# A change to a kernel

A Trainium2 kernel in Tile. Each change is traced through the code before it is run; then its result is given, and at the end why.

## The inputs

From the reference program:

~~~python
kernel_name = 'mk_sandwich_d1_jaxref_r4_19b08c'
~~~

The reference program's inputs, by name, type and shape:

~~~text
L0_attn_x: float32 [1, 2048, 512]
L0_attn_Wq: float32 [512, 512]
L0_attn_Wk: float32 [512, 512]
L0_attn_Wv: float32 [512, 512]
L0_attn_Wo: float32 [512, 512]
L0_attn_Wbeta: float32 [512, 16]
L0_attn_ln_w: float32 [16, 32]
L0_attn_ln_b: float32 [16, 32]
L0_attn_Wg1: float32 [512, 32]
L0_attn_Wg2: float32 [32, 512]
L0_attn_norm_w: float32 [512]
L0_ffn_gate_w: float32 [512, 1536]
L0_ffn_up_w: float32 [512, 1536]
L0_ffn_down_w: float32 [1536, 512]
L0_ffn_gate_scale: float32 [1536]
L0_ffn_up_scale: float32 [1536]
L0_ffn_down_scale: float32 [512]
~~~

## The kernel

This version passes the check below. Parts that the changes do not touch are left out, as marked.

~~~python
from contextlib import ExitStack
import numpy as np
import concourse.bass as bass
import concourse.tile as tile
from concourse import mybir
from concourse._compat import with_exitstack
F32 = mybir.dt.float32
F32R = mybir.dt.float32r
I32 = mybir.dt.int32
AF = mybir.ActivationFunctionType
ALU = mybir.AluOpType
AX = mybir.AxisListType
P = 128
T = 2048
D = 512
NH, DH, CH = 16, 32, 16
NF = 12
NB = T // P
NC = P // CH
NHALF = 4
FB = 512
_CONST = [("ident", 128), ("causal", 128), ("bsel", 16)]
_PARAM = [
    ("lw", 64), ("lb", 64), ("lwt", 4), ("lbt", 4), ("nwt", 4), ("gs", NF), ("us", NF), ("ds", D),
]
SW = 33
def _columns(spec):
    at, out = 0, {}
    for name, n in spec:
        out[name] = (at, at + n)
        at += n
    return out, at
def _constants():
    r = np.arange(P)
    v = {}
    v["ident"] = r[:, None] == r[None, :]
    v["causal"] = r[:, None] <= r[None, :]
    v["bsel"] = r[:, None] == 32 + np.arange(NH)[None, :]
    return np.concatenate([np.asarray(v[n], np.float32).reshape(P, w) for n, w in _CONST], axis=1)
HOP, SIDE_HOP, LOAD = 0.12, 0.5, 3.5
HB, TAIL, SKEW = 5, 4, 2
R_W = 1.0
R_PRE, R_SCO, R_POST = 0.0, 0.2, 1.4
class Event:
    def __init__(self):
        self.at = None
    def set(self, at):
        self.at = at
class Slots:
    def __init__(self, n):
        self.free = [0.0] * n
    def put(self, at):
        self.free.append(at)
class Sched:
    SLACK = {"PE": 0.3, "DVE": 0.3, "ACT": 0.35, "POOL": 0.0, "SP": 0.0}
    def __init__(self):
        self.engine = {"PE": 0.0, "DVE": 0.0, "ACT": 0.0, "POOL": 0.0, "SP": 0.0}
        self.tasks = []
        self.table = None
        self.now = 0.0
    def add(self, gen, rank, chain=False):
        task = dict(gen=gen, rank=rank, ready=self.now, last=None, chain=chain, need=None)
        self.tasks.append(task)
        self._advance(task, None)
    def _advance(self, task, value):
        try:
            task["req"] = task["gen"].send(value)
        except StopIteration:
            self.tasks.remove(task)
    def _settle(self):
        again = True
        while again:
            again = False
            for task in sorted(self.tasks, key=lambda t: t["rank"]):
                kind = task["req"][0]
                if kind == "wait" and task["req"][1].at is not None:
                    task["ready"] = max(task["ready"], task["req"][1].at)
                    task["last"] = None
# ... lines 79 to 88 left out
                elif kind == "take" and len(task["req"][1].free) >= task["req"][2]:
# ... lines 90 to 94 left out
                    again = True
    def _us(self, task):
        us, table = task["req"][2], task["req"][5]
        return us + (1.28 if table not in (None, self.table) else 0.0)
    def _start(self, task):
        eng = task["req"][1]
        hop = 0.0 if task["last"] in (None, eng) else HOP if task["chain"] else SIDE_HOP
        return max(self.engine[eng], task["ready"] + hop)
    def run(self):
        while True:
# ... lines 105 to 117 left out
            for eng in self.engine:
                mine = [(self._start(t), t) for t in ops if t["req"][1] == eng]
                fit = [
                    (s, t) for s, t in mine
                    if t["chain"] or eng not in need or s + self._us(t) <= need[eng] + self.SLACK[eng]
                ]
                if not fit:
                    continue
                first = min(s for s, _ in fit)
                s, t = min(((s, t) for s, t in fit if s <= first + 1e-9), key=lambda x: x[1]["rank"])
                if best is None or s < best[0]:
# ... lines 129 to 133 left out
            self.now = max(self.now, s)
            t["ready"] = s + dur + t["req"][4]
            t["last"] = eng
            self._advance(t, t["ready"])
def op(eng, us, need=None, late=0.0, table=None):
    return ("op", eng, us, need, late, table)
# ... lines 140 to 156 left out
):
    nc = tc.nc
    PSUM = bass.MemoryType.PSUM
    tt, ts, stt = nc.vector.tensor_tensor, nc.vector.tensor_scalar, nc.vector.scalar_tensor_tensor
    gtt, act, dma = nc.gpsimd.tensor_tensor, nc.scalar.activation, nc.sync.dma_start
    const = ctx.enter_context(tc.tile_pool(name="const", bufs=1))
    small = ctx.enter_context(tc.tile_pool(name="small", bufs=4))
    dram = ctx.enter_context(tc.tile_pool(name="dram", bufs=1, space=bass.MemoryType.DRAM))
    def rsqrt_parts(src, shape, scale, eps, pool, tag):
        yield op("DVE", 0.6)
        xs = pool.tile(shape, F32, tag=tag + "x", name=tag + "x")
        ts(xs, src, scale, eps, ALU.mult, ALU.add)
        yi = pool.tile(shape, I32, tag=tag + "i", name=tag + "i")
        ts(yi, xs.bitcast(I32), 1, None, ALU.logical_shift_right)
        ts(yi, yi, -1.0, 1597463007.0, ALU.mult, ALU.add)
        y = yi.bitcast(F32)
        for n in range(3):
            yield op("DVE", 0.6)
            t = pool.tile(shape, F32, tag=tag + "t", name=tag + "t")
            tt(t, xs, y, ALU.mult)
            stt(t, t, -0.5, y, ALU.mult, ALU.mult)
            z = pool.tile(shape, F32, tag=tag + f"y{n % 2}", name=tag + f"y{n}")
            stt(z, t, 1.5, y, ALU.add, ALU.mult)
            y = z
        return y
    eps5 = const.tile([P, 1], F32, tag="eps5", name="eps5")
    nc.vector.memset(eps5, 1e-5)
    eps6 = const.tile([P, 1], F32, tag="eps6", name="eps6")
    nc.vector.memset(eps6, 1e-6)
    xa = const.tile([P, NB, D], F32, tag="xa", name="xa")
# ... lines 187 to 191 left out
    cs = const.tile([P, cn], F32, tag="cs", name="cs")
    nc.scalar.dma_start(cs, cst)
    ps = const.tile([P, pn], F32, tag="ps", name="ps")
    nc.gpsimd.dma_start(ps, prm)
    def C(name):
        return cs[:, ccol[name][0] : ccol[name][1]]
    def V(name):
        return ps[:, pcol[name][0] : pcol[name][1]]
    ident, causal, bsel = C("ident"), C("causal"), C("bsel")
    nwt, gsc, usc, dsc = V("nwt"), V("gs"), V("us"), V("ds")
    w8d = [dram.tile([P, 3, D], F32, tag=f"w8d{f}", name=f"w8d{f}") for f in range(NF)]
    EARLY = 4
    keep = ctx.enter_context(tc.tile_pool(name="keep", bufs=1))
    p_gen = ctx.enter_context(tc.tile_pool(name="p_gen", bufs=5, space=PSUM))
    w8 = [keep.tile([P, 3, D], F32R, tag=f"w8_{f}", name=f"w8_{f}") if 3 <= f < EARLY else None for f in range(NF)]
    with ExitStack() as st1:
        st_p = ExitStack()
        w1 = st1.enter_context(tc.tile_pool(name="w1", bufs=1))
        b2 = st1.enter_context(tc.tile_pool(name="b2", bufs=2))
        b1 = st1.enter_context(tc.tile_pool(name="b1", bufs=1))
        sc = st1.enter_context(tc.tile_pool(name="sc", bufs=2))
        state = st1.enter_context(tc.tile_pool(name="state", bufs=3))
        p_kh = st_p.enter_context(tc.tile_pool(name="p_kh", bufs=1, space=PSUM))
        p_up = st_p.enter_context(tc.tile_pool(name="p_up", bufs=1, space=PSUM))
        def load_w(src, name, pool=keep):
            t = pool.tile([P, 4, D], F32, tag=name, name=name)
            dma(t, src.rearrange("(k p) n -> p k n", p=P))
            return t
        wk_s = load_w(wk, "wk_s")
        wv_s = load_w(wv, "wv_s")
        wgb_s = w1.tile([P, 4, 64], F32, tag="wgb_s", name="wgb_s")
        nc.scalar.dma_start(wgb_s, wgb[:, 0:64].rearrange("(k p) n -> p k n", p=P))
        wg2_s = w1.tile([64, D], F32, tag="wg2_s", name="wg2_s")
# ... lines 225 to 230 left out
        lwb = w1.tile([P, D], F32, tag="lwb", name="lwb")
        lbb = w1.tile([P, D], F32, tag="lbb", name="lbb")
# ... lines 233 to 239 left out
        kbs, krs, rows, zs = [], [], [], []
        lw3 = V("lw").rearrange("p (r e) -> p r e", r=2)
        for n in range(2):
            t = keep.tile([P, NC, 4, 64], F32, tag=f"kb{n}", name=f"kb{n}")
            nc.gpsimd.memset(t, 0.0)
            kbs.append(t)
            t = keep.tile([P, NHALF, 2, P], F32, tag=f"kr{n}", name=f"kr{n}")
            nc.gpsimd.memset(t, 0.0)
            krs.append(t)
            t = w1.tile([P, NHALF, 2, 8, SW], F32, tag=f"row{n}", name=f"row{n}")
            nc.vector.memset(t, 0.0)
            nc.vector.memset(t[:, :, :, 6, DH], 1e-6)
            for i in range(NHALF):
                nc.vector.memset(t[:, i, :, 0, :], 1.0 / DH)
                tt(t[:, i, :, 1, 0:DH], lw3, lw3, ALU.mult)
            rows.append(t)
            t = w1.tile([P, NHALF, 6, 2], F32, tag=f"z{n}", name=f"z{n}")
            nc.vector.memset(t, -float(DH))
            zs.append(t)
        nums = p_kh.tile([P, D], F32, tag="kh", name="kh")
        kh = nums[:, 0 : 2 * DH].rearrange("p (r e) -> p r e", r=2)
        ups = p_up.tile([P, 2, D], F32, tag="up", name="up")
        up = ups[:, :, 0 : 2 * DH]
        sched = Sched()
        gen, tables = Slots(5), Slots(1)
        ready = [Event() for _ in range(NB)]
        half_in = [Event() for _ in range(2 * NB)]
        half_out = [Event() for _ in range(2 * NB)]
        begun = [Event() for _ in range(NB)]
        vb_out = [Event() for _ in range(NB)]
        at_in = [Event() for _ in range(NB)]
        at_out = [Event() for _ in range(NB)]
        done = [Event() for _ in range(NB)]
        chain_end = Event()
        rounded = [Event() for _ in range(NF)]
        made = [Event() for _ in range(NB)]
        front = [Event() for _ in range(NB)]
        kr_in = [Event() for _ in range(2 * NB)]
        data = [{n: Event() for n in ("last_ot", "stored", "scored", "beta", "qt_in")} for _ in range(NB)]
        kc_d = [dram.tile([P, D], F32, tag=f"kc_d{n}", name=f"kc_d{n}") for n in range(2)]
        tg_d = [dram.tile([P, NH, SW], F32, tag=f"tg_d{n}", name=f"tg_d{n}") for n in range(2)]
        vb_d = [dram.tile([P, D], F32, tag=f"vb_d{n}", name=f"vb_d{n}") for n in range(2)]
        heads = [P, NH, DH]
        def by_head(ap):
            return ap.rearrange("p (h e) -> p h e", e=DH)
        def over(ap):
            return ap.unsqueeze(2).to_broadcast(heads)
        def head_rsqrt(src, scale, tag, newton=False):
            yield op("ACT", 0.65)
            sq = b2.tile([P, D], F32, tag="sq", name="sq")
            act(sq, src, AF.Square)
            yield op("DVE", 0.73)
            ss = small.tile([P, NH], F32, tag=tag + "s", name="ss")
            nc.vector.tensor_reduce(ss, by_head(sq), AX.X, ALU.add)
            if newton:
                return (yield from rsqrt_parts(ss, [P, NH], scale, 1e-6, small, tag + "n"))
            yield ("take", tables, 1)
            end = yield op("ACT", 0.3, table="sqrt")
            z = small.tile([P, NH], F32, tag=tag + "z", name="z")
            act(z, ss, AF.Sqrt, bias=eps6, scale=scale)
            tables.put(end)
            yield op("DVE", 0.28)
            r = small.tile([P, NH], F32, tag=tag + "r", name="r")
            nc.vector.reciprocal(r, z)
            return r
        def norm_row(src, tag, newton=False):
            yield op("DVE", 0.73)
            st = small.tile([P, 6], F32, tag=tag + "st", name="st")
            nc.vector.bn_stats(st, src)
            yield op("DVE", 0.18)
            mv = small.tile([P, 2], F32, tag=tag + "mv", name="mv")
            nc.vector.bn_aggr(mv, st)
            if newton:
                r = yield from rsqrt_parts(mv[:, 1:2], [P, 1], 1.0, 1e-5, small, tag + "n")
            else:
                yield ("take", tables, 1)
                end = yield op("ACT", 0.3, table="sqrt")
                z = small.tile([P, 1], F32, tag=tag + "z", name="z")
                act(z, mv[:, 1:2], AF.Sqrt, bias=eps5)
                tables.put(end)
                yield op("DVE", 0.4)
                r = small.tile([P, 1], F32, tag=tag + "r", name="r")
                nc.vector.reciprocal(r, z)
            nb = small.tile([P, 1], F32, tag=tag + "nb", name="nb")
            stt(nb, mv[:, 0:1], -1.0, r, ALU.mult, ALU.mult)
            return r, nb
        def turned(src, dst):
            yield ("take", gen, 1)
            yield op("PE", 0.6)
            pt = p_gen.tile([P, 4, P], F32, tag="gen", name="pt")
            for k in range(4):
                nc.tensor.transpose(pt[:, k, :], src[:, k * P : (k + 1) * P], ident)
            if dst is not None:
                end = yield op("ACT", 0.65)
                nc.scalar.copy(dst, pt)
                gen.put(end)
            return pt
        def product(lhs, rhs, name):
            yield ("take", gen, 1)
            pp = None
            for k in range(4):
                yield op("PE", 1.0)
                if pp is None:
                    pp = p_gen.tile([P, D], F32, tag="gen", name=name)
                nc.tensor.matmul(pp, lhsT=lhs[:, k, :], rhs=rhs[:, k, :], start=(k == 0), stop=(k == 3))
            return pp
        def pre(b):
            d = data[b]
            if b >= 2:
                yield ("wait", front[b - 2])
            r, nb = yield from norm_row(xa[:, b, :], "x")
            if b >= 1:
                yield ("wait", front[b - 1])
# ... lines 353 to 355 left out
            xn = b1.tile([P, D], F32, tag="xn", name="xn")
            act(xn, xa[:, b, :], AF.Identity, bias=nb, scale=r)
            xt = b2.tile([P, 4, P], F32, tag="xt", name="xt")
            yield from turned(xn, xt)
            d["xt"] = xt
            got_k = Event()
            sched.add(pre_sig(b, xt), rank=b + R_PRE + 0.1)
            sched.add(pre_v(b, xt, got_k), rank=b + R_PRE + 0.05)
            pk = yield from product(xt, wk_s, "pk")
            end = yield op("ACT", 0.65)
            kn = b2.tile([P, D], F32, tag="kn", name="kn")
# ... lines 367 to 379 left out
            if b >= 2:
                yield ("wait", begun[b - 1])
                yield ("wait", at_in[b - 2])
            pt = yield from turned(kn, None)
            yield op("ACT", 0.65)
            kt = b2.tile([P, 4, P], F32, tag="kt", name="kt")
            nc.scalar.copy(kt, pt)
            d["kt"] = kt
            for h in range(4):
                end = yield op("ACT", 0.6)
                sl = slice(32 * h, 32 * h + 32)
                nc.scalar.copy(
                    kbs[b % 2][sl, :, :, h * CH : (h + 1) * CH].rearrange("p n g c -> p g n c"),
                    pt[sl].rearrange("p g (n c) -> p g n c", c=CH),
                )
            gen.put(end)
            ready[b].set(end)
            yield ("wait", d["stored"])
            yield ("wait", d["scored"])
            made[b].set(end)
        def load_kr(b, half, stored):
            yield ("wait", stored)
            if b == 0 and half == 1:
                yield ("wait", data[b]["stored"])
            n = 2 * b + half
            if n >= 2:
                yield ("wait", half_out[n - 2])
            src = kc_d[b % 2].rearrange("(c n i) (r q e) -> q n c (i r) e", c=CH, n=2, r=2, q=8)
            dst = krs[n % 2].rearrange("p i r k -> p (i r) k")
            for q in range(8):
                t = yield op("SP", 0.6)
                sl, at = slice(CH * q, CH * q + CH), 32 * (q % 4)
                dma(dst[sl, :, at : at + DH], src[q, half])
            kr_in[n].set(t + LOAD)
        def pre_v(b, xt, got_k):
            d = data[b]
            pv = yield from product(xt, wv_s, "pv")
            if b:
                yield ("wait", data[b - 1]["stored"])
            end = yield op("ACT", 0.65)
            u = b1.tile([P, D], F32, tag="u", name="u")
# ... lines 421 to 430 left out
            m = small.tile([P, NH], F32, tag="tm", name="tm")
# ... lines 432 to 435 left out
            tg = b1.tile([P, NH, SW], F32, tag="tg", name="tg")
# ... lines 437 to 445 left out
            for half in range(2):
                sched.add(load_rows(b, half), rank=b + R_PRE - 1)
        def load_rows(b, half):
            n = 2 * b + half
            if n >= 2:
                yield ("wait", half_out[n - 2])
            row = rows[n % 2]
            t = yield op("SP", 0.6)
            src = tg_d[b % 2].rearrange("(n c i) (r q) e -> n q (c i r) e", c=CH, n=2, r=2)
            dma(row.rearrange("p i r s e -> p (i r) s e")[:, :, 2, :], src[half])
            yield ("at", t + LOAD)
            t = yield op("ACT", 0.25)
            nc.scalar.copy(zs[n % 2][:, :, 4, :], row[:, :, :, 2, DH])
            half_in[n].set(t)
        def pre_sig(b, xt):
# ... lines 461 to 463 left out
            for k in range(4):
                yield op("PE", 0.28)
                if pg is None:
                    pg = p_gen.tile([P, P], F32, tag="gen", name="pg")
                nc.tensor.matmul(pg[0:64, :], lhsT=wgb_s[:, k, :], rhs=xt[:, k, :], start=(k == 0), stop=(k == 3))
            end = yield op("ACT", 0.3)
            gb = b1.tile([64, P], F32, tag="gb", name="gb")
            nc.scalar.copy(gb, pg[0:64, :])
            gen.put(end)
            if b >= 1:
                yield ("wait", data[b - 1]["scored"])
            if b >= 3:
                yield ("wait", done[b - 3])
            yield ("take", gen, 3)
            yield op("PE", 0.28)
            pb = p_gen.tile([P, NH], F32, tag="gen", name="pb")
            nc.tensor.matmul(pb, lhsT=gb, rhs=bsel[0:64, :], start=True, stop=True)
            yield op("PE", 1.0)
            pgt = p_gen.tile([P, D], F32, tag="gen", name="pgt")
            nc.tensor.matmul(pgt, lhsT=gb, rhs=wg2_s, start=True, stop=True)
            pq = None
            for k in range(4):
                yield op("PE", 1.0)
                if pq is None:
                    pq = p_gen.tile([P, D], F32, tag="gen", name="pq")
                nc.tensor.matmul(pq, lhsT=xt[:, k, :], rhs=wq_s[:, k, :], start=(k == 0), stop=(k == 3))
            front[b].set(sched.now)
            sb = b2.tile([P, NH], F32, tag="sb", name="sb")
            sg = b2.tile([P, D], F32, tag="sg", name="sg", bufs=3)
            sq = b1.tile([P, D], F32, tag="sgq", name="sgq")
            yield ("take", tables, 1)
            yield ("rank", -5)
            yield op("ACT", 0.65, table="sig")
            act(sg, pgt, AF.Sigmoid)
            end = yield op("ACT", 0.3, table="sig")
            act(sb, pb, AF.Sigmoid)
            gen.put(end)
            gen.put(end)
            end = yield op("ACT", 0.65 + 1.5, table="sig")
            act(sq, pq, AF.Sigmoid)
            end -= 1.5
            act(small.tile([P, 1], F32, tag="back", name="back"), eps6, AF.Sqrt)
# ... lines 506 to 511 left out
            q = b2.tile([P, D], F32, tag="q", name="q", bufs=3)
            tt(q, pq, sq, ALU.mult)
            gen.put(end)
            qt = b2.tile([P, 4, P], F32, tag="qt", name="qt", bufs=3)
# ... lines 516 to 522 left out
        def scores(b):
            d = data[b]
            yield ("wait", ready[b])
            yield ("wait", d["qt_in"])
            if b:
                yield ("wait", at_out[b - 1])
            at = b1.tile([P, NH, P], F32, tag="at", name="at")
            yield ("take", gen, 4)
            pa = []
            for g in range(4):
                yield op("PE", 0.5)
                for h in range(4):
                    sl = slice(32 * h, 32 * h + 32)
                    if g == 0:
                        pa.append(p_gen.tile([P, 4, P], F32, tag="gen", name="pa"))
# ... lines 538 to 547 left out
        def mask(b, view, h):
            t = yield op("POOL", 1.35)
            gtt(view, view, causal.unsqueeze(1).to_broadcast([P, 4, P]), ALU.mult)
            if h == 3:
                at_in[b].set(t)
        def post(b):
# ... lines 554 to 561 left out
            vbt = b1.tile([P, D], F32, tag="vbt", name="vbt")
# ... lines 563 to 565 left out
            for g in range(4):
                yield op("PE", 0.4)
                if qh is None:
                    qh = p_gen.tile([P, 4, P], F32, tag="gen", name="qh")
# ... lines 570 to 584 left out
            oh = b2.tile([P, 4, P], F32, tag="oh", name="oh", bufs=1)
            nc.scalar.copy(oh, qh)
            gen.put(end)
            pt = yield from turned(oh.rearrange("p g t -> p (g t)"), None)
            pt = pt.rearrange("p g e -> p (g e)")
            r = yield from head_rsqrt(pt, 1.0 / DH, "q", b == NB - 1)
            end = yield op("DVE", 0.75)
            o = b2.tile([P, D], F32, tag="o", name="o")
            tt(by_head(o), by_head(pt), over(r), ALU.mult)
            gen.put(end)
            yield op("POOL", 1.35)
            gtt(o, o, lwb, ALU.mult)
            yield op("POOL", 1.35)
# ... lines 598 to 605 left out
            ot = b1.tile([P, 4, P], F32, tag="ot", name="ot")
            yield from turned(o, ot)
            po = yield from product(ot, wo_s, "po")
            if b + 1 < NB:
                data[b + 1]["last_ot"].set(0.0)
            r, nb = yield from norm_row(po, "y", b == NB - 1)
            if b:
                yield ("wait", done[b - 1])
            end = yield op("ACT", 0.65)
            y = b1.tile([P, D], F32, tag="y", name="y")
# ... lines 616 to 618 left out
            gtt(xa[:, b, :], xa[:, b, :], y, ALU.add)
            done[b].set(end)
        steps = [
            ("PE", 0.45), ("DVE", 0.4), ("DVE", 0.33), ("DVE", 0.47), ("ACT", 0.28, "sqrt"),
            ("DVE", 0.2), ("DVE", 0.2), ("DVE", 0.2), ("ACT", 0.8),
            ("DVE", 0.2), ("DVE", 0.2), ("DVE", 0.2), ("DVE", 0.33), ("DVE", 0.26), ("DVE", 0.23),
            ("PE", 0.66), ("DVE", 0.31),
        ]
        def chain_ops():
            out = []
            for n, (eng, us, *table) in enumerate(steps):
                need, t, last = {}, (0.0 if eng == "ACT" else us), eng
                for m in range(1, len(steps) + 1):
                    e, u, *_ = steps[(n + m) % len(steps)]
                    if e != last:
                        t += HOP
                    need.setdefault(e, t)
                    if not (e == "ACT"):
                        t += u
                    last = e
                need.pop(eng, None)
                out.append(op(eng, us, need, table=table[0] if table else None))
            return out
        def chain():
            ops = chain_ops()
            S = state.tile([P, 4, DH], F32, tag="S0", name="S0")
            nc.vector.memset(S, 0.0)
            full = [P, 2, DH]
            for b in range(NB):
                yield ("wait", ready[b])
                if b >= 2:
                    yield ("wait", at_out[b - 2])
                for i in range(NC):
                    n, ii = 2 * b + i // NHALF, i % NHALF
                    kb, kr, row, z = kbs[b % 2], krs[n % 2], rows[n % 2][:, ii], zs[n % 2][:, ii]
                    step = iter(ops)
                    t = yield next(step)
                    if i == 0:
                        begun[b].set(t)
                        data[b]["S"] = S
                    for g in range(4):
                        half = slice(64 * (g % 2), 64 * (g % 2) + 64)
                        nc.tensor.matmul(kh[half, g // 2, :], lhsT=kb[:, i, g, :], rhs=S[:, g, :], start=True, stop=True)
                    if ii == 0:
                        yield ("wait", half_in[n])
                    yield next(step)
                    tt(
                        row[:, :, 3:6, 0:DH], kh.unsqueeze(2).to_broadcast([P, 2, 3, DH]), row[:, :, 0:3, 0:DH],
                        ALU.mult,
                    )
                    yield next(step)
                    tt(
                        row[:, :, 6:8, 0:DH], kh.unsqueeze(2).to_broadcast([P, 2, 2, DH]), row[:, :, 3:5, 0:DH],
                        ALU.mult,
                    )
                    t0 = yield next(step)
                    nc.vector.tensor_reduce(z[:, 0:4, :].rearrange("p s r -> p r s"), row[:, :, 4:8, :], AX.X, ALU.add)
                    t1 = yield next(step)
                    sk = small.tile([P, 2, 2], F32, tag="sk", name="sk")
                    act(sk[:, 0, :], z[:, 2, :], AF.Sqrt)
                    yield ("at", t0)
                    yield next(step)
                    iv, y = nums[:, 64:66], nums[:, 66:74].rearrange("p (s r) -> p s r", r=2)
                    nc.vector.reciprocal(iv, z[:, 2, :])
                    yield next(step)
                    tt(y, z[:, 1:5, :], iv.unsqueeze(1).to_broadcast([P, 4, 2]), ALU.mult)
                    t2 = yield next(step)
                    k1 = small.tile([P, 2, 2], F32, tag="k1", name="k1")
# ... lines 687 to 693 left out
                    k2 = small.tile([P, 2], F32, tag="k2", name="k2")
                    tt(k2, y[:, 0, :], sk[:, 0, :], ALU.mult)
                    yield next(step)
                    stt(sk[:, 1, :], y[:, 2, :], -1.0, k2, ALU.mult, ALU.subtract)
                    yield next(step)
                    kk = nums[:, 74:78].rearrange("p (s r) -> p s r", r=2)
                    tt(kk, sk, y[:, 3:4, :].to_broadcast([P, 2, 2]), ALU.mult)
                    t4 = yield next(step)
                    m = sc.tile([P, 2, 2, DH], F32, tag="m", name="m")
                    tt(
                        m, row[:, :, 2:4, 0:DH],
                        kk.rearrange("p s r -> p r s").unsqueeze(3).to_broadcast([P, 2, 2, DH]), ALU.mult,
                    )
                    yield ("at", max(t3 + HOP, t4))
                    yield next(step)
                    tt(u, m[:, :, 0, :], u, ALU.add)
                    yield next(step)
                    vb = sc.tile([P, 2, DH], F32, tag="vb", name="vb", bufs=3)
                    tt(vb, m[:, :, 1, :], u, ALU.add)
                    sched.add(give(b, i, vb), rank=-4)
                    if ii == 0:
                        yield ("wait", kr_in[n])
                    t = yield next(step)
                    for r in range(2):
                        for j in range(2):
                            half = slice(64 * j, 64 * j + 64)
                            nc.tensor.matmul(
                                up[:, j, r * DH : r * DH + DH], lhsT=kr[half, ii, r, :], rhs=vb[half, r, :],
                                start=True, stop=True,
                            )
                    if ii == NHALF - 1:
                        half_out[n].set(t)
                    yield next(step)
                    S2 = state.tile([P, 4, DH], F32, tag="S0" if i == NC - 1 else "S", name="S")
                    tt(
                        S2.rearrange("p (r j) e -> p r j e", r=2), S.rearrange("p (r j) e -> p r j e", r=2),
                        up.rearrange("p j (r e) -> p r j e", r=2), ALU.add,
                    )
                    S = S2
            st_p.close()
            more["p_gu"] = ctx.enter_context(tc.tile_pool(name="p_gu", bufs=3, space=PSUM))
            chain_end.set(sched.engine["DVE"])
        def give(b, i, vb):
            yield op("SP", 0.6, late=2.5)
            dst = vb_d[b % 2].rearrange("(n c) (r q e) -> n q c r e", c=CH, r=2, q=8)
            dma(dst[i], vb)
            if i == NC - 1:
                vb_out[b].set(sched.engine["SP"] + LOAD - 1.0)
        rawp = st1.enter_context(tc.tile_pool(name="raw", bufs=2))
        rnd = st1.enter_context(tc.tile_pool(name="rnd", bufs=2))
        def weights():
            yield ("wait", begun[0])
            for f in range(NF):
                cols = slice(f * P, (f + 1) * P)
                yield ("rank", 1.3 * f + R_W)
                for part in range(3):
                    yield op("SP", 0.5, late=LOAD + 1.0)
                    raw = rawp.tile([P, D], F32, tag="raw", name=f"raw{f}_{part}")
# ... lines 752 to 757 left out
                    m = rnd.tile([P, D], F32, tag="m", name="m")
# ... lines 759 to 771 left out
                    w = rnd.tile([P, D], F32R, tag="w", name="w", bufs=1)
# ... lines 773 to 776 left out
        NT, NX = FB // P, T // FB
        more = {}
        YB = 5
# ... lines 780 to 785 left out
        def ffn_load(f):
            yield ("wait", rounded[f])
            if f < 3:
                for ev in (ready[NB - 1], front[NB - 1], data[NB - 1]["stored"]):
                    yield ("wait", ev)
                t = keep.tile([P, 4, D], F32R, tag=("wk_s", "wv_s", "wq_s")[f], name=f"w8_{f}")
                w8[f] = t[:, 0:3, :]
            elif f >= EARLY:
                w8[f] = more["w8p"].tile([P, 3, D], F32R, tag=f"w8_{f}", name=f"w8_{f}")
            end = yield op("SP", 0.6, late=LOAD + 1.0)
            dma(w8[f].bitcast(F32), w8d[f])
            w_in[f].set(end)
        def ffn_pre(tb):
# ... lines 799 to 804 left out
            st = small.tile([P, NT, 6], F32, tag="st2", name="st2", bufs=2)
            mv = small.tile([P, NT, 2], F32, tag="mv2", name="mv2", bufs=2)
# ... lines 807 to 811 left out
            if tb % 2 == 0:
                xh = keep.tile([P, 4, FB], F32R, tag="kb0", name=f"xh_{tb}")
                xl = keep.tile([P, 4, FB], F32R, tag="kb1", name=f"xl_{tb}")
            else:
                xh = more["fb"].tile([P, 4, FB], F32R, tag="xh", name=f"xh_{tb}")
                xl = more["fb"].tile([P, 4, FB], F32R, tag="xl", name=f"xl_{tb}")
            xs[tb] = (xh, xl)
            for s in range(NT):
                yield op("DVE", 0.57)
                xn = more["tmp"].tile([P, D], F32, tag="xn", name="xn2")
# ... lines 822 to 824 left out
                pt = p_gen.tile([P, 4, P], F32, tag="gen", name="pt2")
# ... lines 826 to 834 left out
        def ffn(tb, lo, hi):
            yield ("wait", x_in[tb])
            xh, xl = xs[tb]
            for f in range(lo, hi):
                yield ("wait", w_in[f])
                w, both = w8[f], []
                for half in range(2):
                    yield ("take", gus, 1)
                    pp = None
                    for k in range(4):
                        end = yield op("PE", 0.46)
                        if pp is None:
                            pp = more["p_gu"].tile([P, FB], F32, tag="gu", name="gu")
# ... lines 848 to 866 left out
        def ffn_down(tb, slices):
            if slices[0] == 0:
                yield ("take", gen, NT)
                accs[tb] = [p_gen.tile([P, D], F32, tag="gen", name=f"acc{tb}_{s}") for s in range(NT)]
# ... lines 871 to 886 left out
        def ffn_h(tb, f, pg, pu):
# ... lines 888 to 890 left out
            sg = more["tmp"].tile([P, FB], F32, tag=more["sg"][f % len(more["sg"])], name="sg")
# ... lines 892 to 902 left out
            h = pool.tile([P, 2, FB], F32R, tag=tags[f % len(tags)], name="h")
# ... lines 904 to 909 left out
        def ffn_out(tb, some):
            last, n = tb == NX - 1, len(some)
            st = more["small"].tile([P, n, 6], F32, tag=f"st3{n}", name="st3")
            mv = more["small"].tile([P, n, 2], F32, tag=f"mv3{n}", name="mv3")
            ys = []
            for i, s in enumerate(some):
                yield ("take", yb, 1)
                end = yield op("DVE", 0.75)
                y = more["ft"].tile([P, D], F32, tag="y", name="y", bufs=YB)
# ... lines 919 to 924 left out
            if last:
                yield ("take", tables, 1)
                end = yield op("ACT", 0.3, table="sqrt")
                z = more["small"].tile([P, n], F32, tag="z3", name="z3")
# ... lines 929 to 931 left out
                r = more["small"].tile([P, n], F32, tag="r3", name="r3")
# ... lines 933 to 935 left out
            nb = more["small"].tile([P, n], F32, tag="nb3", name="nb3")
# ... lines 937 to 963 left out
    more["w8p"] = ctx.enter_context(tc.tile_pool(name="w8", bufs=1))
    more["fb"] = ctx.enter_context(tc.tile_pool(name="fb", bufs=1))
    more["ft"] = more["tmp"] = ctx.enter_context(tc.tile_pool(name="ft", bufs=2))
    more["small"] = ctx.enter_context(tc.tile_pool(name="small2", bufs=4))
    hp = ctx.enter_context(tc.tile_pool(name="hp", bufs=HB))
# ... lines 969 to 978 left out
def kernel(**inputs):
# ... lines 980 to 982 left out
    def rows_jhc(v):
        v = v.reshape(2, 2, 4, 1, DH).transpose(1, 2, 3, 0, 4)
        return np.broadcast_to(v, (2, 4, CH, 2, DH)).reshape(P, 2 * DH)
    def rows_hd(v):
        return v.reshape(4, P).T
# ... lines 988 to 1021 left out
    for name, v in ins.items():
        v = np.ascontiguousarray(v)
        arrays[f"in_{name}_dram"] = v
        args.append(
            nc.dram_tensor(f"in_{name}_dram", v.shape, mybir.dt.from_np(v.dtype), kind="ExternalInput").ap()
        )
    args.append(nc.dram_tensor("out_0_dram", (1, T, D), F32, kind="ExternalOutput").ap())
# ... lines 1029 to 1033 left out
~~~

## The check

Each version is built for the chip and then run in the instruction-level simulator with its race detector on. The run must end, and the outputs must be finite and agree with the reference within bounds. A version can fail by a data race, a semaphore race, a deadlock, NaN or inf, wrong values, a read of memory that it has not written, or a refusal by the build. The simulator fills memory that was never written with NaN and refuses most reads of bytes that still belong to an earlier tile. Tile gives a tile its slot at its first write; tiles of one tag take their slots in the order in which the code first writes them, while other ready work may be reordered; a deadlock over slots is found when the kernel is built. The race detector takes semaphore waits and drains, with what follows from them, as order. Queue order serves between TensorE's matmuls and transposes, except in the row-tile case below; on another engine it does not order a compute instruction's write after an earlier compute instruction's read, whatever the distance. It also counts as data races, when nothing orders them, two engines on one PSUM bank and 32-partition quadrant, reads included; two matmuls from different row tiles of one tiling mode into one bank and quadrant; and two Pool instructions in which different Q7 cores both read or both write the same 16 partitions, the cores being counted from each operand's start partition. A wait on an engine's compute instruction covers its earlier compute instructions. Most reads of SBUF or PSUM bytes last written under another tensor's name are refused, padding included.

## Change 1, to the kernel above

~~~diff
--- before.py
+++ after.py
@@ -40,7 +40,8 @@
 HOP, SIDE_HOP, LOAD = 0.12, 0.5, 3.5
 HB, TAIL, SKEW = 5, 4, 2
 R_W = 1.0
-R_PRE, R_SCO, R_POST = 0.0, 0.2, 1.4
+OVER = 3.0
+R_PRE, R_SCO, R_POST = 0.0, 0.2, 1.9
 class Event:
     def __init__(self):
         self.at = None
@@ -119,7 +120,7 @@
                 mine = [(self._start(t), t) for t in ops if t["req"][1] == eng]
                 fit = [
                     (s, t) for s, t in mine
-                    if t["chain"] or eng not in need or s + self._us(t) <= need[eng] + self.SLACK[eng]
+                    if t["chain"] or eng not in need or s + self._us(t) <= need[eng] + self.SLACK[eng] + t["req"][6]
                 ]
                 if not fit:
                     continue
@@ -135,8 +136,8 @@
             t["ready"] = s + dur + t["req"][4]
             t["last"] = eng
             self._advance(t, t["ready"])
-def op(eng, us, need=None, late=0.0, table=None):
-    return ("op", eng, us, need, late, table)
+def op(eng, us, need=None, late=0.0, table=None, over=0.0):
+    return ("op", eng, us, need, late, table, over)
 @with_exitstack
 def kernel_body(
     ctx: ExitStack,
@@ -256,12 +257,15 @@
             t = w1.tile([P, NHALF, 6, 2], F32, tag=f"z{n}", name=f"z{n}")
             nc.vector.memset(t, -float(DH))
             zs.append(t)
+        grams = [None, None]
         nums = p_kh.tile([P, D], F32, tag="kh", name="kh")
         kh = nums[:, 0 : 2 * DH].rearrange("p (r e) -> p r e", r=2)
+        iv, y = nums[:, 64:66], nums[:, 66:74].rearrange("p (s r) -> p s r", r=2)
+        kk = nums[:, 74:78].rearrange("p (s r) -> p s r", r=2)
         ups = p_up.tile([P, 2, D], F32, tag="up", name="up")
         up = ups[:, :, 0 : 2 * DH]
         sched = Sched()
-        gen, tables = Slots(5), Slots(1)
+        gen, tables, sqs, os_ = Slots(5), Slots(1), Slots(1), Slots(1)
         ready = [Event() for _ in range(NB)]
         half_in = [Event() for _ in range(2 * NB)]
         half_out = [Event() for _ in range(2 * NB)]
@@ -274,6 +278,9 @@
         rounded = [Event() for _ in range(NF)]
         made = [Event() for _ in range(NB)]
         front = [Event() for _ in range(NB)]
+        gram_in = [Event() for _ in range(2 * NB)]
+        gram_out = [Event() for _ in range(2 * NB)]
+        turned_x = [Event() for _ in range(NB)]
         kr_in = [Event() for _ in range(2 * NB)]
         data = [{n: Event() for n in ("last_ot", "stored", "scored", "beta", "qt_in")} for _ in range(NB)]
         kc_d = [dram.tile([P, D], F32, tag=f"kc_d{n}", name=f"kc_d{n}") for n in range(2)]
@@ -285,12 +292,14 @@
         def over(ap):
             return ap.unsqueeze(2).to_broadcast(heads)
         def head_rsqrt(src, scale, tag, newton=False):
+            yield ("take", sqs, 1)
             yield op("ACT", 0.65)
-            sq = b2.tile([P, D], F32, tag="sq", name="sq")
+            sq = b1.tile([P, D], F32, tag="sq", name="sq")
             act(sq, src, AF.Square)
-            yield op("DVE", 0.73)
+            end = yield op("DVE", 0.73)
             ss = small.tile([P, NH], F32, tag=tag + "s", name="ss")
             nc.vector.tensor_reduce(ss, by_head(sq), AX.X, ALU.add)
+            sqs.put(end)
             if newton:
                 return (yield from rsqrt_parts(ss, [P, NH], scale, 1e-6, small, tag + "n"))
             yield ("take", tables, 1)
@@ -338,7 +347,7 @@
             yield ("take", gen, 1)
             pp = None
             for k in range(4):
-                yield op("PE", 1.0)
+                yield op("PE", 0.88)
                 if pp is None:
                     pp = p_gen.tile([P, D], F32, tag="gen", name=name)
                 nc.tensor.matmul(pp, lhsT=lhs[:, k, :], rhs=rhs[:, k, :], start=(k == 0), stop=(k == 3))
@@ -349,7 +358,7 @@
                 yield ("wait", front[b - 2])
             r, nb = yield from norm_row(xa[:, b, :], "x")
             if b >= 1:
-                yield ("wait", front[b - 1])
+                yield ("wait", turned_x[b - 1])
             if b >= 2:
                 yield ("wait", made[b - 2])
             yield op("ACT", 0.65)
@@ -357,6 +366,7 @@
             act(xn, xa[:, b, :], AF.Identity, bias=nb, scale=r)
             xt = b2.tile([P, 4, P], F32, tag="xt", name="xt")
             yield from turned(xn, xt)
+            turned_x[b].set(0.0)
             d["xt"] = xt
             got_k = Event()
             sched.add(pre_sig(b, xt), rank=b + R_PRE + 0.1)
@@ -381,22 +391,50 @@
                 yield ("wait", begun[b - 1])
                 yield ("wait", at_in[b - 2])
             pt = yield from turned(kn, None)
-            yield op("ACT", 0.65)
+            end = yield op("ACT", 0.65)
             kt = b2.tile([P, 4, P], F32, tag="kt", name="kt")
             nc.scalar.copy(kt, pt)
+            gen.put(end)
             d["kt"] = kt
             for h in range(4):
-                end = yield op("ACT", 0.6)
+                end = yield op("POOL", 0.75)
                 sl = slice(32 * h, 32 * h + 32)
-                nc.scalar.copy(
+                nc.gpsimd.tensor_copy(
                     kbs[b % 2][sl, :, :, h * CH : (h + 1) * CH].rearrange("p n g c -> p g n c"),
-                    pt[sl].rearrange("p g (n c) -> p g n c", c=CH),
+                    kt[sl].rearrange("p g (n c) -> p g n c", c=CH),
                 )
-            gen.put(end)
             ready[b].set(end)
+            for half in range(2):
+                sched.add(gram(b, half), rank=b + R_PRE - 1)
             yield ("wait", d["stored"])
             yield ("wait", d["scored"])
             made[b].set(end)
+        def gram(b, half):
+            n = 2 * b + half
+            if n >= 2:
+                yield ("wait", gram_out[n - 2])
+            yield ("take", gen, 1)
+            pr = None
+            for i in range(NHALF * half, NHALF * half + NHALF):
+                if b == 0 and i == 0:
+                    continue
+                yield op("PE", 0.45)
+                if pr is None:
+                    pr = p_gen.tile([P, NHALF, 2, 64], F32, tag="gen", name="pr")
+                last = kbs[b % 2][:, i - 1] if i else kbs[(b - 1) % 2][:, NC - 1]
+                for g in range(4):
+                    at = slice(64 * (g % 2), 64 * (g % 2) + 64)
+                    nc.tensor.matmul(
+                        pr[at, i % NHALF, g // 2, :], lhsT=last[:, g, :], rhs=kbs[b % 2][:, i, g, :],
+                        start=True, stop=True,
+                    )
+            end = yield op("ACT", 0.65)
+            first = 1 if n == 0 else 0
+            t = b2.tile([P, NHALF, 2, 64], F32, tag="gram", name="gram")
+            nc.scalar.copy(t[:, first:], pr[:, first:])
+            gen.put(end)
+            grams[n % 2] = t
+            gram_in[n].set(end)
         def load_kr(b, half, stored):
             yield ("wait", stored)
             if b == 0 and half == 1:
@@ -478,12 +516,12 @@
             yield op("PE", 0.28)
             pb = p_gen.tile([P, NH], F32, tag="gen", name="pb")
             nc.tensor.matmul(pb, lhsT=gb, rhs=bsel[0:64, :], start=True, stop=True)
-            yield op("PE", 1.0)
+            yield op("PE", 0.88)
             pgt = p_gen.tile([P, D], F32, tag="gen", name="pgt")
             nc.tensor.matmul(pgt, lhsT=gb, rhs=wg2_s, start=True, stop=True)
             pq = None
             for k in range(4):
-                yield op("PE", 1.0)
+                yield op("PE", 0.88)
                 if pq is None:
                     pq = p_gen.tile([P, D], F32, tag="gen", name="pq")
                 nc.tensor.matmul(pq, lhsT=xt[:, k, :], rhs=wq_s[:, k, :], start=(k == 0), stop=(k == 3))
@@ -493,13 +531,13 @@
             sq = b1.tile([P, D], F32, tag="sgq", name="sgq")
             yield ("take", tables, 1)
             yield ("rank", -5)
-            yield op("ACT", 0.65, table="sig")
+            yield op("ACT", 0.65, table="sig", over=OVER)
             act(sg, pgt, AF.Sigmoid)
-            end = yield op("ACT", 0.3, table="sig")
+            end = yield op("ACT", 0.3, table="sig", over=OVER)
             act(sb, pb, AF.Sigmoid)
             gen.put(end)
             gen.put(end)
-            end = yield op("ACT", 0.65 + 1.5, table="sig")
+            end = yield op("ACT", 0.65 + 1.5, table="sig", over=OVER)
             act(sq, pq, AF.Sigmoid)
             end -= 1.5
             act(small.tile([P, 1], F32, tag="back", name="back"), eps6, AF.Sqrt)
@@ -588,8 +626,9 @@
             pt = yield from turned(oh.rearrange("p g t -> p (g t)"), None)
             pt = pt.rearrange("p g e -> p (g e)")
             r = yield from head_rsqrt(pt, 1.0 / DH, "q", b == NB - 1)
+            yield ("take", os_, 1)
             end = yield op("DVE", 0.75)
-            o = b2.tile([P, D], F32, tag="o", name="o")
+            o = b1.tile([P, D], F32, tag="o", name="o")
             tt(by_head(o), by_head(pt), over(r), ALU.mult)
             gen.put(end)
             yield op("POOL", 1.35)
@@ -605,6 +644,7 @@
                 yield ("wait", d["last_ot"])
             ot = b1.tile([P, 4, P], F32, tag="ot", name="ot")
             yield from turned(o, ot)
+            os_.put(0.0)
             po = yield from product(ot, wo_s, "po")
             if b + 1 < NB:
                 data[b + 1]["last_ot"].set(0.0)
@@ -619,58 +659,70 @@
             gtt(xa[:, b, :], xa[:, b, :], y, ALU.add)
             done[b].set(end)
         steps = [
-            ("PE", 0.45), ("DVE", 0.4), ("DVE", 0.33), ("DVE", 0.47), ("ACT", 0.28, "sqrt"),
-            ("DVE", 0.2), ("DVE", 0.2), ("DVE", 0.2), ("ACT", 0.8),
-            ("DVE", 0.2), ("DVE", 0.2), ("DVE", 0.2), ("DVE", 0.33), ("DVE", 0.26), ("DVE", 0.23),
-            ("PE", 0.66), ("DVE", 0.31),
+            ("DVE", 0.4, 0.0), ("DVE", 0.33, 0.4), ("ACT", 0.3, 0.45), ("DVE", 0.47, 0.73), ("ACT", 0.28, 1.32),
+            ("DVE", 0.2, 1.2), ("DVE", 0.2, 1.4), ("DVE", 0.2, 1.6), ("ACT", 0.8, 1.92),
+            ("DVE", 0.2, 1.8), ("DVE", 0.2, 2.0), ("DVE", 0.2, 2.2), ("DVE", 0.33, 2.4), ("PE", 0.45, 2.8),
+            ("DVE", 0.26, 2.84), ("DVE", 0.23, 3.1), ("PE", 0.3, 3.45), ("PE", 0.55, 3.75),
         ]
+        period = 3.87
         def chain_ops():
             out = []
-            for n, (eng, us, *table) in enumerate(steps):
-                need, t, last = {}, (0.0 if eng == "ACT" else us), eng
+            for n, (eng, us, at) in enumerate(steps):
+                need = {}
                 for m in range(1, len(steps) + 1):
-                    e, u, *_ = steps[(n + m) % len(steps)]
-                    if e != last:
-                        t += HOP
-                    need.setdefault(e, t)
-                    if not (e == "ACT"):
-                        t += u
-                    last = e
+                    e, _, start = steps[(n + m) % len(steps)]
+                    need.setdefault(e, start - at + (period if n + m >= len(steps) else 0.0))
                 need.pop(eng, None)
-                out.append(op(eng, us, need, table=table[0] if table else None))
+                out.append(op(eng, us, need, table="sqrt" if (eng, us) == ("ACT", 0.28) else None))
             return out
+        def k_S(b, i, S, stop):
+            for g in range(4):
+                half = slice(64 * (g % 2), 64 * (g % 2) + 64)
+                nc.tensor.matmul(
+                    kh[half, g // 2, :], lhsT=kbs[b % 2][:, i, g, :], rhs=S[:, g, :], start=True, stop=stop,
+                )
         def chain():
             ops = chain_ops()
             S = state.tile([P, 4, DH], F32, tag="S0", name="S0")
             nc.vector.memset(S, 0.0)
-            full = [P, 2, DH]
+            yield ("wait", ready[0])
+            t_kh = yield op("PE", 0.45)
+            k_S(0, 0, S, True)
+            t_up = 0.0
             for b in range(NB):
-                yield ("wait", ready[b])
                 if b >= 2:
                     yield ("wait", at_out[b - 2])
                 for i in range(NC):
                     n, ii = 2 * b + i // NHALF, i % NHALF
-                    kb, kr, row, z = kbs[b % 2], krs[n % 2], rows[n % 2][:, ii], zs[n % 2][:, ii]
+                    end = b == NB - 1 and i == NC - 1
+                    kr, row, z = krs[n % 2], rows[n % 2][:, ii], zs[n % 2][:, ii]
                     step = iter(ops)
-                    t = yield next(step)
-                    if i == 0:
-                        begun[b].set(t)
-                        data[b]["S"] = S
-                    for g in range(4):
-                        half = slice(64 * (g % 2), 64 * (g % 2) + 64)
-                        nc.tensor.matmul(kh[half, g // 2, :], lhsT=kb[:, i, g, :], rhs=S[:, g, :], start=True, stop=True)
                     if ii == 0:
                         yield ("wait", half_in[n])
+                    if i == 0:
+                        begun[b].set(t_kh)
+                    yield ("at", t_kh + HOP)
                     yield next(step)
                     tt(
                         row[:, :, 3:6, 0:DH], kh.unsqueeze(2).to_broadcast([P, 2, 3, DH]), row[:, :, 0:3, 0:DH],
                         ALU.mult,
                     )
-                    yield next(step)
+                    t0 = yield next(step)
                     tt(
                         row[:, :, 6:8, 0:DH], kh.unsqueeze(2).to_broadcast([P, 2, 2, DH]), row[:, :, 3:5, 0:DH],
                         ALU.mult,
                     )
+                    op_S = next(step)
+                    if b or i:
+                        yield ("at", t_up + HOP)
+                        yield op_S
+                        S = state.tile([P, 4, DH], F32, tag="S" if i else "S0", name="S")
+                        nc.scalar.copy(
+                            S.rearrange("p (r j) e -> p r j e", r=2), up.rearrange("p j (r e) -> p r j e", r=2),
+                        )
+                    if i == 0:
+                        data[b]["S"] = S
+                    yield ("at", t0)
                     t0 = yield next(step)
                     nc.vector.tensor_reduce(z[:, 0:4, :].rearrange("p s r -> p r s"), row[:, :, 4:8, :], AX.X, ALU.add)
                     t1 = yield next(step)
@@ -678,7 +730,6 @@
                     act(sk[:, 0, :], z[:, 2, :], AF.Sqrt)
                     yield ("at", t0)
                     yield next(step)
-                    iv, y = nums[:, 64:66], nums[:, 66:74].rearrange("p (s r) -> p s r", r=2)
                     nc.vector.reciprocal(iv, z[:, 2, :])
                     yield next(step)
                     tt(y, z[:, 1:5, :], iv.unsqueeze(1).to_broadcast([P, 4, 2]), ALU.mult)
@@ -696,7 +747,6 @@
                     yield next(step)
                     stt(sk[:, 1, :], y[:, 2, :], -1.0, k2, ALU.mult, ALU.subtract)
                     yield next(step)
-                    kk = nums[:, 74:78].rearrange("p (s r) -> p s r", r=2)
                     tt(kk, sk, y[:, 3:4, :].to_broadcast([P, 2, 2]), ALU.mult)
                     t4 = yield next(step)
                     m = sc.tile([P, 2, 2, DH], F32, tag="m", name="m")
@@ -704,32 +754,45 @@
                         m, row[:, :, 2:4, 0:DH],
                         kk.rearrange("p s r -> p r s").unsqueeze(3).to_broadcast([P, 2, 2, DH]), ALU.mult,
                     )
+                    op_K = next(step)
+                    if not end:
+                        nb, ni = (b, i + 1) if i + 1 < NC else (b + 1, 0)
+                        n2 = 2 * nb + ni // NHALF
+                        yield ("wait", ready[nb])
+                        yield ("wait", gram_in[n2])
+                        yield op_K
+                        k_S(nb, ni, S, False)
                     yield ("at", max(t3 + HOP, t4))
                     yield next(step)
                     tt(u, m[:, :, 0, :], u, ALU.add)
-                    yield next(step)
+                    t5 = yield next(step)
                     vb = sc.tile([P, 2, DH], F32, tag="vb", name="vb", bufs=3)
                     tt(vb, m[:, :, 1, :], u, ALU.add)
                     sched.add(give(b, i, vb), rank=-4)
+                    if end:
+                        break
+                    t_kh = yield next(step)
+                    for r in range(2):
+                        for j in range(2):
+                            half = slice(64 * j, 64 * j + 64)
+                            nc.tensor.matmul(
+                                kh[half, r, :], lhsT=grams[n2 % 2][half, ni % NHALF, r, :], rhs=vb[half, r, :],
+                                start=False, stop=True,
+                            )
+                    if ni % NHALF == NHALF - 1:
+                        gram_out[n2].set(t_kh)
                     if ii == 0:
                         yield ("wait", kr_in[n])
-                    t = yield next(step)
+                    t_up = yield next(step)
                     for r in range(2):
                         for j in range(2):
                             half = slice(64 * j, 64 * j + 64)
                             nc.tensor.matmul(
                                 up[:, j, r * DH : r * DH + DH], lhsT=kr[half, ii, r, :], rhs=vb[half, r, :],
-                                start=True, stop=True,
+                                start=(b == 0 and i == 0), stop=True,
                             )
                     if ii == NHALF - 1:
-                        half_out[n].set(t)
-                    yield next(step)
-                    S2 = state.tile([P, 4, DH], F32, tag="S0" if i == NC - 1 else "S", name="S")
-                    tt(
-                        S2.rearrange("p (r j) e -> p r j e", r=2), S.rearrange("p (r j) e -> p r j e", r=2),
-                        up.rearrange("p j (r e) -> p r j e", r=2), ALU.add,
-                    )
-                    S = S2
+                        half_out[n].set(t_up)
             st_p.close()
             more["p_gu"] = ctx.enter_context(tc.tile_pool(name="p_gu", bufs=3, space=PSUM))
             chain_end.set(sched.engine["DVE"])
~~~

### Trace

1. Hunks in order.
- Scheduler: `R_POST` 1.4→1.9, `OVER = 3.0`, a seventh field on `op`, and slack in `fit`.
- Setup: `grams`; `iv`, `y`, `kk` become fixed views of `nums` (PSUM pool `p_kh`); `Slots(1)` objects `sqs` and `os_`; events `gram_in`, `gram_out`, `turned_x`.
- `head_rsqrt`: `sq` moves from `b2` to `b1`, behind `sqs`.
- `product`: timing only.
- `pre`: waits on `turned_x[b-1]` where it waited on `front[b-1]`; `kbs` is filled by Pool from `kt` where ACT filled it from PSUM `pt`; two `gram` tasks are spawned.
- `gram`: a new `gen` PSUM tile `pr` and a `b2` tile `gram`.
- `pre_sig`: timing and `over`.
- `post`: `o` moves to `b1`, behind `os_`.
- `steps`/`chain_ops`: rewritten. New `k_S`.
- `chain`: kh is now kS (`stop=False`) plus gram·vb (`start=False`); `up` accumulates over all chunks, `start=(b == 0 and i == 0)`; S becomes an ACT copy of `up`.

2. Scheduler fields. `_us` reads indices 2 and 5, and the new `t["req"][6]` is read only for tasks in `ops`. If every such request comes from `op`, it has index 6; `ops` is built in left-out lines of `run`. The local helper `over(ap)` and the keyword `over=` do not collide.

3. SBUF. `gram` is 4·2·64·4 = 2048 B in two buffers, +4096 B. `sq` and `o` each drop one 2048 B buffer, -4096 B. The net is zero.

4. `gram` first trip: b=0, half=0. i=0 is skipped; i=1..3 write `pr[:, 1..3]`, and `first = 1` copies only `[:, 1:]`. Is `grams[0][.., 0, ..]` read unwritten? The first gram read is for ni=1, and n2=0 covers ni=1..3. At b=1, half 0, i=0 uses `kbs[0][:, NC - 1]`. Every read entry is written. `pr` is 512 fp32, one bank. Its lhsT covers 128 partitions and its output 64, so only one row tile is involved.

5. Can `kbs` be overwritten before `gram` reads it? `gram(b,0)` reads `kbs[(b-1)%2]`, which pre(b+1) rewrites. pre(b+1) waits on `begun[b]`, set from `t_kh` after the chain passed `yield ("wait", gram_in[n2])` for n2=2b. The read is therefore traced first. The chain's own reads of block b's `kbs` end before `begun[b+1]`, which pre(b+2) awaits. This closes.

6. Rotation of `gram` tiles. gram n waits on `gram_out[n - 2]`, set after the matmul for ni%4 == 3, so two buffers suffice. Can the chain block at the end of a block? At i=7 it waits on `ready[b+1]`, which needs `begun[b]` (set at i=0) and `at_in[b-1]`; the printed lines need nothing from post(b). The last trip (b=15, i=7) has `end` true, skips k_S and breaks.

7. Pool copies. `nc.gpsimd.tensor_copy` goes SBUF to SBUF from `kt`, legal for Pool, with matching shapes [32, 4, 8, 16]. Cores count from the operand's start: h=1 puts cores 0–1 on partitions 32–63, which the setup `nc.gpsimd.memset(t, 0.0)` wrote with cores 2–3. The Trainium skill's GPSIMD page says program order does not order Q7 cores. The dependency is a write after a write on a tile that Tile tracks, and Tile generates the semaphores for those. No missing wait is visible, though this remains some risk.

8. The removed wait `front[b - 1]`. It made `pgt(b-1)` traced before pre_sig(b) existed. `gb` has one buffer. Can `gb(b)` be traced before `pgt(b-1)` reads the old `gb`? pre(b) still waits on `made[b - 2]`, which implies `scored` of b-2, the wait that pre_sig(b-1) makes; `done[b-4]` and `("take", gen, 3)` remain. The order is not forced by the printed lines. If it inverts, `gb(b)` waits for a slot while `pg(b)` holds one bank of five; PE work for b-1 may still go ahead in the other banks. A deadlock is possible but not shown; parts of `_settle` and `pre_sig` are left out. `xt` is safe: two buffers, and `front[b - 2]` is still awaited.

9. `kh` accumulation by hand. `nums` is [128, 512] fp32, one bank; `kh[.., r, :]` is columns 32r..32r+31. k_S with `start=True`, `stop=False`:
- g=0: partitions 0–63, columns 0–31. Clears the bank's bits in quadrants 0–1, sets columns 0–31.
- g=1: partitions 64–127, columns 0–31. The same in quadrants 2–3.
- g=2: partitions 0–63, columns 32–63, again `start=True`.
- g=3: partitions 64–127, columns 32–63.

What does g=2 do to g=0's bits? The Trainium skill's PSUM page states that `first_mm` clears the bits over the whole 2 KiB bank on the quadrants written, whichever bytes the matmul writes. So g=2 clears columns 0–31 in quadrants 0–1 and g=3 does so in quadrants 2–3. The data stays, the bits are gone.

Next come the four gram matmuls, `start=False`. For r=0 they hit columns 0–31 with clear bits and overwrite. For r=1 they hit columns 32–63 with set bits and add. So `kh[:, 0, :]` becomes gram·vb alone and k·S is lost, on every step from the third chunk on.

Does a line in between restore the bits? `tt(u, ...)` and `tt(vb, ...)` run on DVE, and such writes do not touch them. Nothing closes this.

10. The first chunk (b=0, i=0) uses `k_S(0, 0, S, True)` with no gram added, so it is right. At chunk 1, S holds only `up`'s first product, as follows.

11. `up` by hand. `ups` is [128, 2, 512], so j selects a bank, and each matmul writes 128 partitions. First trip, start on all four: (r0,j0) sets bank 0 columns 0–31; (r0,j1) the same in bank 1; (r1,j0) starts again in bank 0 and clears columns 0–31; (r1,j1) likewise in bank 1. The S copied for i=1 is still right, since the data stays. At i=1, `start=False`: r=0 finds clear bits and overwrites, so the first chunk's update vanishes from half the heads; r=1 adds. From i=2 on both add. A second value error of the same kind. The old code was immune: every matmul there had `start=True` and S was added on DVE.

12. PSUM conflicts. In gram·vb, row tiles 0 and 64 write partitions 0–63 and 64–127, different quadrants. In `up`, the two row tiles write different banks. DVE reads of `y` and `kk` in the `kh` bank precede k_S in trace order, and Tile serialises a same-bank pair of two engines within a tile. No race appears.

13. Weighing. The slot inversion of step 8 and the Pool order of step 7 are only possible. The lost k·S in step 9 is certain on every schedule from chunk 2 on, and step 11 adds to it. The numbers stay finite: the overwritten values are real products, and `z[:, 2, :]`, which is rooted and inverted, comes from squares plus an epsilon. The forecast is a run that ends with outputs that differ from the reference.

Verdict before the run: it gives wrong values (chance of passing: 14 in 100).

### Result

The version deadlocked.

~~~text
DeadlockException: Deadlock detected!
Tile gb_1444 (needed by I-1445, InstTensorCopy from kernel.py::509) is waiting for a slot of tag 'gb' (without tag= or offset=, a tile's tag is its name) of pool 'b1' (bufs=1); all of that tag's slots are held by gb_1203.
If the tiles on a line above must be live at the same time, raise bufs= for their tag or give some of them another tag.
  line 1092, in kernel: with tile.TileContext(nc, schedule_with_timeline_sim=True) as tc:
~~~

## Trying a fix

Step 8 found this: `gb_1444`, written by I-1445 (`kernel.py::509`), is the later block's `gb`; `gb_1203`, the earlier one, holds the only slot of `b1`. `pre_sig` must regain `front[b - 1]`. Steps 9 and 11 need their start flags mended, and step 7's `memset` is moved to another engine as a precaution.

~~~diff
--- before.py
+++ after.py
@@ -243,5 +243,5 @@
         for n in range(2):
             t = keep.tile([P, NC, 4, 64], F32, tag=f"kb{n}", name=f"kb{n}")
-            nc.gpsimd.memset(t, 0.0)
+            nc.vector.memset(t, 0.0)
             kbs.append(t)
             t = keep.tile([P, NHALF, 2, P], F32, tag=f"kr{n}", name=f"kr{n}")
@@ -497,4 +497,6 @@
             half_in[n].set(t)
         def pre_sig(b, xt):
+            if b >= 1:
+                yield ("wait", front[b - 1])
             d = data[b]
             yield ("take", gen, 1)
@@ -680,5 +682,5 @@
                 half = slice(64 * (g % 2), 64 * (g % 2) + 64)
                 nc.tensor.matmul(
-                    kh[half, g // 2, :], lhsT=kbs[b % 2][:, i, g, :], rhs=S[:, g, :], start=True, stop=stop,
+                    kh[half, g // 2, :], lhsT=kbs[b % 2][:, i, g, :], rhs=S[:, g, :], start=(g < 2), stop=stop,
                 )
         def chain():
@@ -790,5 +792,5 @@
                             nc.tensor.matmul(
                                 up[:, j, r * DH : r * DH + DH], lhsT=kr[half, ii, r, :], rhs=vb[half, r, :],
-                                start=(b == 0 and i == 0), stop=True,
+                                start=(b == 0 and i == 0 and r == 0), stop=True,
                             )
                     if ii == NHALF - 1:
~~~

The wait puts both readers of the old `gb` before the next one is written, and `pre_sig` most likely holds no `gen` slot there, while `pre` keeps its early start. One start per bank and quadrant leaves the other columns' bits clear, so they overwrite once and then add. No buffer grows. The changed trace order may expose another slot cycle, and left-out lines of `pre_v` and `post` may hide more faults; slightly better than even. Chance of passing: 57 in 100.

The patched version stopped with an error in the simulator.

~~~text
RuntimeError: I-356: start=False matmul into kh_177 outside an open accumulation group in that PSUM bank (none started, already stopped, or the data belongs to another group): missing start=True?
~~~

### A second try, on top of the first

The slot deadlock is gone; the patch of the start flags fell short. I-356 starts nothing and writes `kh_177` outside an open group. So early a number most likely is the first `k_S(0, 0, S, True)`: `g=0` and `g=1` start and stop, then `g=2` comes with `start=False`. The same slip stands elsewhere: the gram matmuls for `r=0` stop before those for `r=1`, and `up` stops in every chunk, then continues without a start. A repair has to give each product a whole group. Holding `up` open would put a read of S inside its group in each chunk. So gram·vb gets its own columns, `kg`, DVE adds it to k·S, with slot 6 of `row` as scratch, and S is again added to `up` on DVE.

~~~diff
--- before.py
+++ after.py
@@ -261,4 +261,5 @@
         nums = p_kh.tile([P, D], F32, tag="kh", name="kh")
         kh = nums[:, 0 : 2 * DH].rearrange("p (r e) -> p r e", r=2)
+        kg = nums[:, 128 : 128 + 2 * DH].rearrange("p (r e) -> p r e", r=2)
         iv, y = nums[:, 64:66], nums[:, 66:74].rearrange("p (s r) -> p s r", r=2)
         kk = nums[:, 74:78].rearrange("p (s r) -> p s r", r=2)
@@ -682,5 +683,5 @@
                 half = slice(64 * (g % 2), 64 * (g % 2) + 64)
                 nc.tensor.matmul(
-                    kh[half, g // 2, :], lhsT=kbs[b % 2][:, i, g, :], rhs=S[:, g, :], start=(g < 2), stop=stop,
+                    kh[half, g // 2, :], lhsT=kbs[b % 2][:, i, g, :], rhs=S[:, g, :], start=True, stop=stop,
                 )
         def chain():
@@ -706,4 +707,7 @@
                     yield ("at", t_kh + HOP)
                     yield next(step)
+                    if b or i:
+                        nc.vector.tensor_copy(row[:, :, 6, 0:DH], kh)
+                        tt(kh, kg, row[:, :, 6, 0:DH], ALU.add)
                     tt(
                         row[:, :, 3:6, 0:DH], kh.unsqueeze(2).to_broadcast([P, 2, 3, DH]), row[:, :, 0:3, 0:DH],
@@ -719,8 +723,10 @@
                         yield ("at", t_up + HOP)
                         yield op_S
-                        S = state.tile([P, 4, DH], F32, tag="S" if i else "S0", name="S")
-                        nc.scalar.copy(
-                            S.rearrange("p (r j) e -> p r j e", r=2), up.rearrange("p j (r e) -> p r j e", r=2),
+                        S2 = state.tile([P, 4, DH], F32, tag="S" if i else "S0", name="S")
+                        tt(
+                            S2.rearrange("p (r j) e -> p r j e", r=2), S.rearrange("p (r j) e -> p r j e", r=2),
+                            up.rearrange("p j (r e) -> p r j e", r=2), ALU.add,
                         )
+                        S = S2
                     if i == 0:
                         data[b]["S"] = S
@@ -764,5 +770,5 @@
                         yield ("wait", gram_in[n2])
                         yield op_K
-                        k_S(nb, ni, S, False)
+                        k_S(nb, ni, S, True)
                     yield ("at", max(t3 + HOP, t4))
                     yield next(step)
@@ -779,6 +785,6 @@
                             half = slice(64 * j, 64 * j + 64)
                             nc.tensor.matmul(
-                                kh[half, r, :], lhsT=grams[n2 % 2][half, ni % NHALF, r, :], rhs=vb[half, r, :],
-                                start=False, stop=True,
+                                kg[half, r, :], lhsT=grams[n2 % 2][half, ni % NHALF, r, :], rhs=vb[half, r, :],
+                                start=True, stop=True,
                             )
                     if ni % NHALF == NHALF - 1:
@@ -792,5 +798,5 @@
                             nc.tensor.matmul(
                                 up[:, j, r * DH : r * DH + DH], lhsT=kr[half, ii, r, :], rhs=vb[half, r, :],
-                                start=(b == 0 and i == 0 and r == 0), stop=True,
+                                start=True, stop=True,
                             )
                     if ii == NHALF - 1:
~~~

Every matmul into `nums` and `ups` now starts and stops its own group, and the sums are made on DVE, each with one PSUM input. Columns 128 to 191 of `nums` have no other printed use, and slot 6 of `row` is rewritten before it is read again. The planned order and the buffer counts stay, so the slot cycle should not return. The simulator stopped early, so a race or a value fault in later code may still show. Chance of passing: 72 in 100.

The patched version passed the check.

The run confirms the patch as a whole; the patched version was not run on a chip. It cures the deadlock. Moving the `memset` was not tested alone. The first try's hunk shows that `pre_sig` holds no `gen` slot at the wait, which is its first statement. By the written-bits rule the first try's start flags give the right sums: they fell short of the simulator's group check. "A repair has to give each product a whole group" is therefore a choice that meets that check and not a rule of the chip. The patch gives up accumulation over several matmuls in `kh` and `up`, and S on ACT, and `pg` also waits for `front[b - 1]`. Another place to mend: `steps` still plans S as `("ACT", 0.3, 0.45)`.

## Why change 1 failed

By the Tile rule stated in the check, a tile takes its slot at its first write; the build names the tile that still holds it. Before the change, `pre` awaited `front[b - 1]`, set after the `pq` matmuls, and so after `pb` and `pgt`. Without that wait `pre_sig(b)` can write its `gb` in the traced order before those two matmuls of block b-1 have read the earlier one, which keeps the only slot until they have. The message names the two tiles, but not what held the readers back.

The second fault has its own rule: the simulator's group check takes a `start=False` matmul that it checks only inside an open group. The Trainium skill's PSUM page gives `last_mm` no observable effect, so on those stop flags only the checker objects.

On a chip. The build stops while the instructions are being ordered, so no program exists and nothing reaches a chip.

The trace in hindsight. Step 8 found the removed wait, the single `gb` buffer and the possible inversion, then let them go with "PE work for b-1 may still go ahead in the other banks". That was not checked. `pre_sig(b-1)` asks for three of five slots at once, so tasks that take one can pass it. The wait on `made[b - 2]` covers `scored`, but neither `done[b-4]` nor that take. With `R_POST` raised to 1.9, a later `done` is likely.

Step 13 ranked wrong values first, though a deadlock found in the build comes before any value. The lost bits of steps 9 and 11 follow from the PSUM page's whole-bank clear, but no run shows their effect, and the patched version no longer depends on them.

Steps 9 and 11 followed the bits and not the groups. In step 11, `up` goes on with `start=False` after `stop=True`. The first try's run shows that the simulator refused a `start=False` matmul outside an open group, so without the deadlock the change would likely have stopped in the simulator before any comparison with the reference.

To carry over. When a wait between generator tasks is removed or made weaker, check each tag written after it: with n buffers, if all n slots are held, the readers of one of the tiles that hold them must be traced before the new first write, or be able to run without it. For PSUM sums, follow both the written bits, which decide the values on the chip, and the group: the simulator's group check refuses a `start=False` matmul that it checks unless a group was started in that bank and quadrant and is not yet stopped.
